# A change to a kernel

A Trainium2 kernel in Tile for eight cores. Each change is traced through the code before it is run; then its result is given, and at the end why.

## The inputs

From the reference program:

~~~python
kernel_name = 'mk_xattn_ffn_d2_seqx_r8_2553f0'
~~~

The reference program's inputs, by name, type and shape, before any split over the cores:

~~~text
x: bfloat16 [16, 64, 256]
ctx_512: bfloat16 [16, 64, 64]
L0_ffn_router_w: bfloat16 [8, 256]
L0_ffn_gate_w: bfloat16 [8, 512, 256]
L0_ffn_up_w: bfloat16 [8, 512, 256]
L0_ffn_down_w: bfloat16 [8, 256, 512]
L1_xattn_Wq: bfloat16 [2048, 256]
L1_xattn_w_kc_q: bfloat16 [16, 128, 192]
L1_xattn_w_kc_kv: bfloat16 [16, 128, 64]
L1_xattn_W_qr: bfloat16 [16, 192, 64]
L1_xattn_W_kr: bfloat16 [16, 64, 64]
L1_xattn_Wo: bfloat16 [256, 2048]
L1_ffn_weight: bfloat16 [256, 256]
L1_ffn_scale: bfloat16 [256]
L1_ffn_expert_masks: bfloat16 [32, 256, 256]
L1_ffn_router_w: bfloat16 [32, 256]
~~~

## The kernel

This version passes the check below. Parts that the changes do not touch are left out, as marked.

~~~python
import numpy as np
from concourse import mybir
F = mybir.dt.float32
B = mybir.dt.bfloat16
H = mybir.dt.float16
ALU = mybir.AluOpType
ACT = mybir.ActivationFunctionType
AX = mybir.AxisListType
EPS = 1e-5
RND = 1536.0
I16 = mybir.dt.int16
C8 = ("core_a", "core_b", "hbm")
# ... lines 13 to 28 left out
def _tables():
    ident = np.eye(128, dtype=np.float16)
    sel = np.zeros((128, 2, 2, 2, 64), np.float16)
    for kk in range(4):
        for half in range(2):
            for g in range(4):
                sel[32 * kk + kk * 8 + half * 4 + g, half, g // 2, g % 2, :] = 1
    s32 = np.arange(64, dtype=np.float32)
    def rope(dim):
        inv = (1.0 / 10000.0 ** (np.arange(0, dim, 2, dtype=np.float32) / dim)).astype(np.float32)
        f = s32[:, None] * inv[None, :]
        return np.repeat(np.sin(f), 2, axis=-1), np.repeat(np.cos(f), 2, axis=-1)
# ... lines 41 to 45 left out
    sk2 = sk.copy()
# ... lines 47 to 54 left out
    cen = np.full((128, 2, 257), -1.0 / 256.0, np.float16)
    for c in range(2):
        cen[np.arange(128), c, c * 128 + np.arange(128)] += 1
    cen[:, :, 256] = 1.0 / 256.0
    return ident, sel.reshape(128, 512), c2, rq.reshape(96, 1024), cen.reshape(128, 514)
def kernel(tc, ins, outs):
    nc = tc.nc
    with nc.allow_low_precision(reason="fp16/bf16 operands"):
        with tc.sbuf_pool(name="sb", bufs=1) as p, tc.sbuf_pool(name="wk", bufs=3) as wk, \
                tc.psum_pool(name="pa", bufs=4) as pa, tc.psum_pool(name="pb", bufs=3) as pb, \
                tc.psum_pool(name="ph", bufs=1) as ph:
            ET = mybir.EngineType
# ... lines 67 to 95 stand in the diff
        self.ops = {}
    def add(self, name, eng, fn, deps=(), reads=(), alloc=(), rel=0.0, boost=0.0):
        assert name not in self.ops
        self.ops[name] = fn
    def issue(self, engines, bank):
        for item in SCHEDULE.split():
            name, e, b = item.split("/")
# ... lines 103 to 105 left out
def _emit(tc, ins, outs, p, wk, pa, pb, ph):
    nc = tc.nc
    V, S, G, T = nc.vector, nc.scalar, nc.gpsimd, nc.tensor
# ... lines 109 to 116 left out
    def sb(shape, dt, name):
        cnt[0] += 1
        return p.tile(shape, dt, name=name, tag=f"{name}_{cnt[0]}")
    def w(shape, dt, name, tag=None):
        return wk.tile(shape, dt, name=name, tag=tag or name)
    def psA(shape, dt, name):
        return pa.tile(shape, dt, name=name, tag="A")
    def psB(shape, dt, name):
        return pb.tile(shape, dt, name=name, tag="B")
    def exchange(dst, stream):
        return tc.collective(replica_groups=GROUPS, shared_outs=[dst], sems=1, stream=stream)
    def send(cc, dst, src, kw=dict(repeat="R p f -> S p R f")):
        cc.remote_dma_broadcast_einops(dst, src, remote_sem=cc.sems[0], **kw)
        cc.wait_inc(cc.sems[0], 16, acquire=[dst])
    D = nc.sync.dma_start
    x = sb([128, 256], B, "x")
    D(out=x[:], in_=ins["x"][:].rearrange("b s d -> (b s) d"))
    ctx = sb([128, 2, 64], B, "ctx")
    cin = ins["ctx_512"][:].rearrange("b s d -> s b d")
    S.dma_start(out=ctx[0:64], in_=cin)
    identt = sb([128, 128], H, "ident")
    D(out=identt[:], in_=id_d[:])
    ident = identt[:]
    S.dma_start(out=ctx[64:128], in_=cin)
    wraw = {}
    for nm in ("gate", "up"):
        t = sb([128, 4, 256], B, nm + "_raw")
        D(out=t[:], in_=ins[f"L0_ffn_{nm}_w"][0].rearrange("(c p) d -> p c d", p=128))
        wraw[nm] = t
    sel = sb([128, 512], H, "sel")
    D(out=sel[:], in_=sel_d[:])
    wqr = sb([96, 2, 2, 64], B, "wqr")
    for half in range(2):
        D(out=wqr[:, half], in_=ins["L1_xattn_W_qr"][:, half * 96:(half + 1) * 96, :].rearrange("h q r -> q h r"))
    t = sb([128, 2, 512], B, "down_raw")
    D(out=t[:], in_=ins["L0_ffn_down_w"][0].rearrange("(c p) d -> p c d", p=128))
    wraw["down"] = t
    wkr = sb([64, 2, 64], B, "wkr")
    D(out=wkr[:], in_=ins["L1_xattn_W_kr"][:].rearrange("h d r -> d h r"))
    wq = sb([128, 2, 256], B, "wq")
    D(out=wq[:], in_=ins["L1_xattn_Wq"][:].rearrange("(h k) d -> k h d", k=128))
    kcq = sb([128, 2, 192], B, "kcq")
    D(out=kcq[:], in_=ins["L1_xattn_w_kc_q"][:].rearrange("h k q -> k h q"))
    kckv = sb([128, 2, 64], B, "kckv")
    D(out=kckv[:], in_=ins["L1_xattn_w_kc_kv"][:].rearrange("h k d -> k h d"))
    wo = sb([128, 2, 256], B, "wo")
    D(out=wo[:], in_=ins["L1_xattn_Wo"][:].rearrange("(c p) k -> p c k", p=128))
    cen = sb([128, 2, 257], H, "cen")
    D(out=cen[:], in_=cen_d[:].rearrange("p (c n) -> p c n", c=2))
    c2 = sb([128, 128], H, "c2")
    D(out=c2[:], in_=c2_d[:])
    rw0 = sb([8, 256], B, "rw0")
    D(out=rw0[:], in_=ins["L0_ffn_router_w"][:])
    fw = sb([128, 2, 256], B, "fw")
    D(out=fw[:], in_=ins["L1_ffn_weight"][:].rearrange("(c p) i -> p c i", p=128))
    fsc = sb([128, 256], B, "fsc")
    D(out=fsc[:], in_=ins["L1_ffn_scale"][:].partition_broadcast(128))
    rw1 = sb([32, 256], B, "rw1")
    D(out=rw1[:], in_=ins["L1_ffn_router_w"][:])
    rot_t = sb([96, 2, 512], H, "rot_t")
    D(out=rot_t[:], in_=rq_d[:].rearrange("q (a n) -> q a n", a=2))
    msk = sb([128, 4, 2, 256], B, "msk")
    D(out=msk[:], in_=ins["L1_ffn_expert_masks"][:].rearrange("e (c p) i -> p e c i", p=128))
# ... lines 180 to 183 left out
        for _ in range(n):
# ... lines 185 to 190 left out
    nm = sb([128, 32], H, "nm")
    V.memset(nm[:], 0.0)
# ... lines 193 to 202 left out
    NW = 1218
    wsend = sb([128, NW], H, "wsend")
    wall_ = sb([128, 8, NW], H, "wall_")
    cc1 = exchange(rcv[:], "x1")
    cc = cc1.__enter__()
# ... lines 208 to 212 left out
    V.tensor_scalar(ve0[:], mv[:, 1:2], EPS, None, ALU.add)
# ... lines 214 to 218 left out
    kbp = [psB([128, 2, 4, 64], H, "kbp") for _ in range(2)]
    for half in range(2):
        for b in range(2):
            for g in range(4):
                T.transpose(kbp[half][:, b, g], ctxz[:, b, half, g].rearrange("t k g d -> t (k g d)"), ident[0:64, 0:64])
# ... lines 224 to 227 left out
    S.copy(KB[:, 0], kbp[0][:])
    qT = sb([128, 2, 128], H, "qT")
    qp = psB([128, 2, 128], H, "qp")
    for half in range(2):
        T.transpose(qp[:, half], q0[:, half * 128:(half + 1) * 128], ident)
# ... lines 233 to 236 left out
    G.tensor_copy(identb[:], ident)
    identf = sb([128, 128], F, "identf")
    G.tensor_copy(identf[:], ident)
    nident = sb([128, 128], B, "nident")
    G.tensor_scalar(nident[:], ident, -1.0, 0.0, ALU.mult, ALU.add)
    ncen = sb([128, 2, 257], H, "ncen")
    G.tensor_scalar(ncen[:], cen[:], -1.0, 0.0, ALU.mult, ALU.add)
# ... lines 244 to 247 left out
    G.tensor_tensor(t2[:, :, 0:32], ctx[:, :, 32:64], c2[:, 64:96].unsqueeze(1).to_broadcast([128, 2, 32]), ALU.mult)
    G.tensor_tensor(t2[:, :, 32:64], ctx[:, :, 0:32], c2[:, 96:128].unsqueeze(1).to_broadcast([128, 2, 32]), ALU.mult)
    kvr = sb([128, 2, 64], H, "kvr")
    G.tensor_tensor(kvr[:], t1[:], t2[:], ALU.add)
    cols = sb([128, 3], F, "cols")
    def abs_sum(i, nmw):
# ... lines 254 to 260 stand in the diff
            for b in range(2):
                T.matmul(Sb[kk][64 * b:64 * b + 64, half], lhsT=qT[32 * kk:32 * kk + 32, half, 64 * b:64 * b + 64],
# ... lines 263 to 268 stand in the diff
    nth = sb([128, 3], F, "nth")
    def mean_abs(c0, c1_):
        totp = psB([128, 3], F, "totp")
        T.matmul(totp[:, c0:c1_], lhsT=ones[:], rhs=cols[:, c0:c1_], start=True, stop=True)
        return totp
    def thresholds(totp, c0, c1_):
        V.tensor_scalar(bw[:, c0:c1_], totp[:, c0:c1_], 1.0 / 131072.0, EPS, ALU.mult, ALU.max)
        V.tensor_scalar(th[:, c0:c1_], bw[:, c0:c1_], 0.5, None, ALU.mult)
# ... lines 277 to 287 stand in the diff
        V.tensor_copy(nmT[:], nmp[:])
        for kk in (2 * pr, 2 * pr + 1):
            st_ = psA([128, 4, 128], F, "s0")
            for hg in range(4):
                half, gp = hg // 2, hg % 2
                for b in range(2):
                    o_ = st_[:, hg, 64 * b:64 * b + 64]
                    T.matmul(o_, lhsT=KB[32 * kk:32 * kk + 32, half, b, 2 * gp:2 * gp + 2].rearrange("p g t -> p (g t)"),
                             rhs=qT[32 * kk:32 * kk + 32, half, 64 * b:64 * b + 64], start=True, stop=False,
                             tile_position=(32 * kk, 0))
                    T.matmul(o_, lhsT=sel[32 * kk:32 * kk + 32, hg * 128:(hg + 1) * 128],
                             rhs=nmT[32 * kk:32 * kk + 32, 64 * b:64 * b + 64], start=False, stop=True,
                             tile_position=(32 * kk, 0))
            S.activation(E0[:, kk], st_[:], ACT.Exp, scale=float(1.0 / np.sqrt(8.0)))
    tern = {}
    def compare(i, nmw):
        raw = wraw[nmw][:].rearrange("p a c -> p (a c)")
        pos = w([128, 1024], B, "pos", "rl")
        neg = w([128, 1024], B, "neg", "r2")
        V.tensor_scalar(pos[:], raw, th[:, i:i + 1], None, ALU.is_gt)
        V.tensor_scalar(neg[:], raw, nth[:, i:i + 1], None, ALU.is_lt)
        tern[nmw] = (pos, neg)
    wT = {}
    def transpose_weight(nmw):
        wt = sb([128, 1024], B, nmw + "T")
        pos, neg = tern[nmw]
        for j in range(2):
            wp = psB([128, 512], F, "wp")
            for c in range(4):
                o = c * 256 + j * 128
                T.matmul(wp[:, c * 128:(c + 1) * 128], lhsT=pos[:, o:o + 128], rhs=identb[:], start=True, stop=False)
                T.matmul(wp[:, c * 128:(c + 1) * 128], lhsT=neg[:, o:o + 128], rhs=nident[:], start=False, stop=True)
            S.copy(wt[:, j * 512:(j + 1) * 512], wp[:])
        wT[nmw] = wt
    def transpose_down():
        wt = sb([128, 4, 258], H, "downT")
        pos, neg = tern["down"]
        for ic in range(4):
            wp = psB([128, 257], F, "wp")
            for hc in range(2):
                o = hc * 512 + ic * 128
                T.matmul(wp[:], lhsT=pos[:, o:o + 128], rhs=cen[:, hc], start=hc == 0, stop=False)
# ... lines 330 to 336 stand in the diff
    for kk in range(4):
        for half in range(2):
            k = half * 4 + kk
            for gp in range(2):
                for b in range(2):
                    T.matmul(op_[64 * b:64 * b + 64, k * 2 + gp].rearrange("p a c -> p (a c)"),
                             lhsT=E0[:, kk, half * 2 + gp, 64 * b:64 * b + 64],
                             rhs=VB[:, b, k].rearrange("p a c -> p (a c)"), start=True, stop=True,
                             tile_position=(0, 64 * b))
# ... lines 346 to 350 left out
    def centre(a, b_, name):
        xs = sb([128, 256], F, name)
        sm_ = sb([128, 1], F, name + "sm")
        V.tensor_tensor_reduce(out=xs[:], in0=a, in1=b_, scale=1.0, scalar=0.0, op0=ALU.add, op1=ALU.add, accum_out=sm_[:])
        nmn = sb([128, 1], F, name + "nm")
        V.tensor_scalar(nmn[:], sm_[:], -1.0 / 256.0, None, ALU.mult)
        return xs, nmn
    def rstd(xc_, name, up=1.0):
        ssq = sb([128, 1], F, name + "sq")
        jk = w([128, 256], F, "sqj", "qb")
# ... lines 361 to 363 left out
        def finish():
            G.tensor_scalar(ve[:], ssq[:], 1.0 / 256.0, EPS / (up * up), ALU.mult, ALU.add)
            G.tensor_tensor(rs[:], ve[:], nhalf[:], ALU.pow)
        return rs, finish
    x1, nmean = centre(ao[:].rearrange("p h d -> p (h d)"), x[:], "x1")
    transpose_weight("gate")
    xc = sb([128, 256], F, "xc")
    V.tensor_scalar(xc[:], x1[:], nmean[:], None, ALU.add)
    M1 = sb([128, 1], F, "M1")
    V.tensor_reduce(M1[:], xc[:], axis=AX.X, op=ALU.max, apply_absolute_value=True)
# ... lines 374 to 380 stand in the diff
    mcl = sb([128, 1], F, "mcl")
    V.tensor_scalar(mcl[:], M1[:], float(EPS * np.sqrt(EPS)), 1.0 / 127.0, ALU.max, ALU.mult)
    rcl = sb([128, 1], F, "rcl")
    V.reciprocal(rcl[:], mcl[:])
    xq = sb([128, 256], H, "xq")
    V.tensor_scalar(xq[:], xc[:], rcl[:], RND, ALU.mult, ALU.add)
    xqp = psB([128, 2, 128], H, "xqp")
    for half in range(2):
        T.transpose(xqp[:, half], xq[:, half * 128:(half + 1) * 128], ident)
# ... lines 390 to 393 left out
    trp = psB([128, 2, 96], B, "trp")
# ... lines 395 to 398 left out
    trp2 = psB([128, 64], B, "trp2")
# ... lines 400 to 402 left out
    xcp = psB([128, 2, 128], F, "xcp")
# ... lines 404 to 407 left out
    rwp = psB([128, 2, 8], B, "rwp")
    for half in range(2):
        T.transpose(rwp[:, half], rw0[:, half * 128:(half + 1) * 128], identb[0:8, 0:8])
    rw0T = sb([128, 2, 8], F, "rw0T")
    V.tensor_copy(rw0T[:], rwp[:])
    woT = sb([128, 2, 258], H, "woT")
    for h in range(2):
        wop = psB([128, 257], F, "wop")
# ... lines 416 to 432 stand in the diff
        ap_ = psB([128, 384], F, "ap")
        for h in range(2):
            T.matmul(ap_[:, h * 192:(h + 1) * 192], lhsT=wq[:, h, c * 128:(c + 1) * 128], rhs=kcq[:, h], start=True, stop=True)
        S.copy(wsend[:, c * 384:(c + 1) * 384], ap_[:])
    def prep_m():
        mp = psB([128, 192], F, "mp")
        for h in range(2):
            T.matmul(mp[64 * h:64 * h + 64], lhsT=wkrT[64 * h:64 * h + 64], rhs=wqrT[64 * h:64 * h + 64], start=True, stop=True, tile_position=(64 * h, 64 * h))
        V.tensor_copy(wsend[:, 768:960], mp[:])
    def prep_v():
        vp = psB([128, 257], F, "vp")
        for h in range(2):
            T.matmul(vp[64 * h:64 * h + 64], lhsT=kckv[:, h], rhs=woT[:, h, 0:257], start=True, stop=True, tile_position=(0, 64 * h))
        V.tensor_copy(wsend[:, 960:1217], vp[:])
    mx8 = sb([128, 8], F, "mx8")
    nv1 = sb([128, 1], F, "nv1")
    e8 = sb([128, 8], F, "e8")
    cw = sb([128, 8], F, "cw")
    cs = sb([128, 1], F, "cs")
    rcs = sb([128, 1], F, "rcs")
    comb = sb([128, 8], F, "comb")
# ... lines 454 to 456 left out
        V.scalar_tensor_tensor(nv1[:], mx8[:, 0:1], -1.0, rs1[:], ALU.mult, ALU.mult)
    def combine_weights():
        S.activation(e8[:], lg[:], ACT.Exp, bias=nv1[:], scale=rs1[:])
        V.scalar_tensor_tensor(cw[:], lg[:], mx8[:, 1:2], e8[:], ALU.is_ge, ALU.mult, accum_out=cs[:])
        V.reciprocal(rcs[:], cs[:])
        V.tensor_scalar(comb[:], cw[:], rcs[:], None, ALU.mult)
# ... lines 463 to 472 stand in the diff
    yr = sb([128, 8, 258], B, "yr")
    G.memset(y[:, :, 257:258], 0.0)
    rcf = rcv[:, :, 256:258].bitcast(F).rearrange("p r o -> p (r o)")
    ga = sb([128, 8], F, "ga")
    V.tensor_scalar(ga[:], rcf, bw[:, 0:1], None, ALU.mult)
    ua = sb([128, 8], F, "ua")
    V.tensor_scalar(ua[:], rcf, bu127[:], None, ALU.mult)
    V.memset(wsend[:, 1217:1218], 0.0)
    P = _Ops()
    cls = [None]
    f = {}
    W_AT = 10.4
    def op(name, eng, deps=(), reads=(), alloc=(), rel=0.0, boost=0.0):
        def reg(fn):
            P.add(name, eng, fn, deps, reads, alloc, rel, boost)
            return fn
        return reg
    def copy(e, o_, i_):
        (S.copy if e is S else V.tensor_copy)(o_, i_)
    def psP(shape, dt, name):
        return (psA if cls[0] == "A" else psB)(shape, dt, name)
    def ffn_ops(r):
        def first(nm):
            def go(e):
                t = f[nm, r] = psP([128, 512], F, nm)
                for half in range(2):
                    T.matmul(t[:], lhsT=rcv[:, r, half * 128:(half + 1) * 128].bitcast(B), rhs=wT[nm][:, half * 512:(half + 1) * 512], start=half == 0, stop=half == 1)
            return go
        P.add(f"gate{r}", {"PE": .53}, first("gate"), deps=[f"up{r - 1}"] if r else [], alloc=["P"])
        P.add(f"up{r}", {"PE": .53}, first("up"), deps=[f"gate{r}"], alloc=["P"])
        @op(f"rl{r}", {"S": .57}, reads=[f"gate{r}"], alloc=["rl"])
        def _(e):
            f["rl", r] = w([128, 512], F, "rl")
            S.activation(f["rl", r][:], f["gate", r][:], ACT.Relu, scale=ga[:, r:r + 1])
        @op(f"r2{r}", {"S": .52}, reads=[f"rl{r}"], alloc=["r2"])
        def _(e):
            f["r2", r] = w([128, 512], F, "r2")
            S.activation(f["r2", r][:], f["rl", r][:], ACT.Square)
        @op(f"act{r}", {"V": .66}, reads=[f"up{r}", f"r2{r}"], alloc=["act"])
        def _(e):
            f["act", r] = w([128, 512], F, "act")
            V.scalar_tensor_tensor(f["act", r][:], f["up", r][:], ua[:, r:r + 1], f["r2", r][:], ALU.mult, ALU.mult)
        @op(f"mm{r}", {"V": .6}, reads=[f"act{r}"], alloc=["mm"])
        def _(e):
            f["mm", r] = w([128, 1], F, "mm")
            V.tensor_reduce(f["mm", r][:], f["act", r][:], axis=AX.X, op=ALU.max, apply_absolute_value=True)
        @op(f"vv{r}", {"V": .07}, reads=[f"mm{r}"], alloc=["vv"])
        def _(e):
            f["vv", r] = w([128, 1], F, "vv")
            V.tensor_scalar(f["vv", r][:], f["mm", r][:], 1.0 / 127.0, EPS, ALU.mult, ALU.max)
        @op(f"rv{r}", {"V": .07}, reads=[f"vv{r}"], alloc=["rv"])
        def _(e):
            f["rv", r] = w([128, 1], F, "rv")
            V.reciprocal(f["rv", r][:], f["vv", r][:])
        @op(f"tm{r}", {"V": .4, "G": .66}, reads=[f"act{r}", f"rv{r}"], alloc=["tm"])
        def _(e):
            f["tm", r] = w([128, 512], H, "tm")
            e.tensor_scalar(f["tm", r][:], f["act", r][:], f["rv", r][:], RND, ALU.mult, ALU.add)
        @op(f"ys{r}", {"G": .14}, reads=[f"vv{r}"], alloc=["ys"])
        def _(e):
            f["ys", r] = w([128, 1], F, "ys")
            G.tensor_tensor(f["ys", r][:], f["vv", r][:], bd127[:], ALU.mult)
        @op(f"T{r}", {"PE": .26}, deps=[f"D{r - 2}"] if r >= 2 else [], reads=[f"tm{r}"], alloc=["P"])
        def _(e):
            f["qtp", r] = psP([128, 512], H, "qtp")
            for ic in range(4):
                T.transpose(f["qtp", r][:, ic * 128:(ic + 1) * 128], f["tm", r][:, ic * 128:(ic + 1) * 128], ident)
        @op(f"qt{r}", {"V": .33}, reads=[f"T{r}"], alloc=["qt"])
# ... lines 541 to 547 stand in the diff
                T.matmul(f["yp", r][:], lhsT=f["qt", r][:, ic * 128:(ic + 1) * 128], rhs=wT["down"][:, ic, 0:257], start=ic == 0, stop=ic == 3)
        @op(f"y{r}", {"S": .36, "V": .36}, reads=[f"D{r}", f"ys{r}"], boost=(7 - r) * 2.0)
        def _(e):
            if e is S:
# ... lines 552 to 589 stand in the diff
    @op("cw", {"V": .14}, deps=["e8"])
    def _(e):
        V.scalar_tensor_tensor(cw[:], lg[:], mx8[:, 1:2], e8[:], ALU.is_ge, ALU.mult, accum_out=cs[:])
    @op("rcs", {"V": .07}, deps=["cw"])
    def _(e):
        V.reciprocal(rcs[:], cs[:])
    @op("comb", {"V": .13}, deps=["rcs"])
    def _(e):
# ... lines 598 to 614 stand in the diff
                f["kmp", r, h] = t = psP([96, 2, 2, 128], F, "kmp")
# ... lines 616 to 622 stand in the diff
    wpos = sb([128, 512], B, "wpos")
    wneg = sb([128, 512], B, "wneg")
    fwf = fw[:].rearrange("p c i -> p (c i)")
    P.add("wpos", {"V": .2}, lambda e: V.tensor_scalar(wpos[:], fwf, 0.25, None, ALU.is_gt))
    P.add("wneg", {"V": .2}, lambda e: V.tensor_scalar(wneg[:], fwf, -0.25, None, ALU.is_lt))
    wts = sb([128, 2, 256], B, "wts")
    Wall = [sb([128, 8, 1024], B, f"Wall{e}") for e in range(2)]
    wms = [sb([128, 1024], B, f"wm{e}") for e in range(2)]
    @op("wtp", {"PE": .53}, deps=["wpos", "wneg"], alloc=["P"])
    def _(e):
        f["wtp"] = wtp = psP([128, 2, 256], F, "wtp")
        for ic in range(2):
            for oc in range(2):
                o = oc * 256 + ic * 128
                T.matmul(wtp[:, ic, oc * 128:(oc + 1) * 128], lhsT=wpos[:, o:o + 128], rhs=identb[:], start=True, stop=False)
                T.matmul(wtp[:, ic, oc * 128:(oc + 1) * 128], lhsT=wneg[:, o:o + 128], rhs=nident[:], start=False, stop=True)
    @op("wts", {"V": .6}, reads=["wtp"])
    def _(e):
        V.tensor_tensor(wts[:], f["wtp"][:], fsc[:].unsqueeze(1).to_broadcast([128, 2, 256]), ALU.mult)
    for m in range(4):
        def go(e, m=m):
            f["mk", m] = t = psP([128, 2, 256], B, "mkp")
            for ic in range(2):
                for oc in range(2):
                    T.transpose(t[:, ic, oc * 128:(oc + 1) * 128], msk[:, m, oc, ic * 128:(ic + 1) * 128], identb[:])
        P.add(f"mk{m}", {"PE": .27}, go, deps=["wtp"], alloc=["P"])
        def go(e, m=m):
            V.tensor_tensor(wms[m // 2][:, (m % 2) * 512:(m % 2 + 1) * 512], f["mk", m][:].rearrange("p a c -> p (a c)"), wts[:].rearrange("p a c -> p (a c)"), ALU.mult)
        P.add(f"wm{m}", {"V": .34}, go, deps=["wts"], reads=[f"mk{m}"])
    for r in range(8):
        ffn_ops(r)
    @op("x2send", {"G": .1}, deps=[f"y{r}" for r in range(8)] + [f"diag{q}" for q in range(4)])
    def _(e):
        send(f["c2"], yr[:], y[:], dict(rearrange="R p S f -> S p R f"))
        f["cc2"].__exit__(None, None, None)
    for i in range(2):
        def go(e, i=i):
            f["wf", i] = exchange(Wall[i][:], f"wf{i}")
            f["wfc", i] = f["wf", i].__enter__()
        P.add(f"we{i}", {"G": .05}, go, deps=["x2send" if i == 0 else "wfs0"], rel=30.0 * i)
        def go(e, i=i):
            send(f["wfc", i], Wall[i][:], wms[i][:])
            f["wf", i].__exit__(None, None, None)
        P.add(f"wfs{i}", {"G": .3}, go, deps=[(f"we{i}", 2.4), f"wm{2 * i}", f"wm{2 * i + 1}"], rel=36.0 * i, boost=6.0 - 4 * i)
    h2t = sb([128, 256], H, "h2t")
    hT = sb([128, 2, 128], H, "hT")
    xc2 = sb([128, 256], F, "xc2")
    mean2 = sb([128, 1], F, "mean2")
    xc2u = sb([128, 256], F, "xc2u")
    GR = [(0, 1), (2, 3), (4, 5), (6,), (7,)]
    @op("x2p", {"PE": .9}, deps=[("x2send", 2.1)], alloc=["P"])
    def _(e):
        f["x2p"] = psP([128, 257], F, "x2p")
        for i in range(8):
            T.matmul(f["x2p"][:], lhsT=diag[:, i], rhs=yr[:, i, 0:257], start=i == 0, stop=i == 7)
    @op("h2t", {"V": .34}, reads=["x2p"])
    def _(e):
        V.scalar_tensor_tensor(h2t[:], f["x2p"][:, 0:256], 1.0 / UP, xcs[:], ALU.mult, ALU.add)
    @op("sq2", {"S": .4}, deps=["h2t"], alloc=["qb"])
    def _(e):
        f["rs2"], f["fin2"] = rstd(h2t[:], "l2", UP)
    @op("rs2", {"G": .7}, reads=["sq2"], boost=3.0)
    def _(e):
        f["fin2"]()
    @op("hp", {"PE": .13}, deps=["h2t"], alloc=["P"])
    def _(e):
        f["hp"] = psP([128, 2, 128], H, "hp")
        for half in range(2):
            T.transpose(f["hp"][:, half], h2t[:, half * 128:(half + 1) * 128], ident)
    @op("hT", {"V": .2}, reads=["hp"])
    def _(e):
        V.tensor_copy(hT[:], f["hp"][:])
    @op("xc2", {"V": .34}, reads=["x2p"], boost=6.0)
    def _(e):
        V.scalar_tensor_tensor(xc2[:], f["x2p"][:, 0:256], 1.0 / UP, xcs[:], ALU.mult, ALU.add)
    @op("mean2", {"V": .07}, reads=["x2p"], boost=6.0)
    def _(e):
        V.tensor_tensor(mean2[:], f["x2p"][:, 256:257], nmean[:], ALU.subtract)
    @op("xc2u", {"G": .36}, deps=["xc2"])
    def _(e):
        G.tensor_scalar(xc2u[:], xc2[:], UP, 0.0, ALU.mult, ALU.add)
# ... lines 704 to 708 left out
    def query_ops(r):
        @op(f"Q{r}", {"PE": .53}, deps=["hT"], alloc=["P"])
        def _(e):
            f["Q", r] = t = psP([96, 2, 2, 128], F, "qbp")
            for h in range(2):
                for half in range(2):
                    for c in range(2):
                        T.matmul(t[:, h, half], lhsT=Aall(c, r, h * 192 + half * 96, 96), rhs=hT[:, c], start=c == 0, stop=c == 1)
        @op(f"qb{r}", {"S": .48, "V": .6}, reads=[f"Q{r}"], alloc=["qb"])
        def _(e):
            f["qb", r] = w([96, 512], H, "qb")
            copy(e, f["qb", r][:], f["Q", r][:].rearrange("p h a t -> p (h a t)"))
        for i, nm in enumerate(("qc", "qs")):
            def go(e, i=i, nm=nm):
                f[nm, r] = t = p.tile([96, 2, 2, 128], H, name=nm, tag=f"{nm}{n_q[i] % 4}")
                n_q[i] += 1
                e.tensor_tensor(t[:].rearrange("p h a t -> p (h a t)"), f["qb", r][:], rot_t[:, i], ALU.mult)
            P.add(f"{nm}{r}", {"V": .34, "G": 1.11} if nm == "qs" else {"V": .34}, go, reads=[f"qb{r}"], alloc=[nm])
    def group_ops(g):
# ... lines 728 to 732 left out
        for j, r in enumerate(rs):
            def go(e, j=j, r=r):
                if j == 0:
                    f["sc", g] = psP([128, n, 2, 64], F, "sc")
                sc, qc, qs = f["sc", g], f["qc", r], f["qs", r]
                for h in range(2):
                    for b in range(2):
                        terms = [(qc, 0, 0), (qc, 1, 1), (qs, 1, 0), (qs, 0, 1)]
                        for i, (qq, a, kh) in enumerate(terms):
                            T.matmul(sc[64 * b:64 * b + 64, j, h], lhsT=qq[:, h, a, 64 * b:64 * b + 64], rhs=KM[:, h, r, kh, 64 * b:64 * b + 64],
                                     start=j == 0 and h == 0 and i == 0, stop=i == 3, tile_position=(0, 64 * b), skip_group_check=True)
# ... lines 744 to 746 left out
        def _(e):
            f["nx", g] = w([128, 2 * n], F, "nx")
            V.tensor_reduce(f["nx", g][:], f["sc", g][:].rearrange("p j h l -> p (j h) l"), axis=AX.X, op=ALU.max, negate=True)
        @op(f"NX{g}", {"PE": .4 if two else .25}, reads=[f"nx{g}", s0])
        def _(e):
            T.matmul(f["sc", g][:].rearrange("p j h l -> p (j h) l"), lhsT=identf[:], rhs=f["nx", g][:].unsqueeze(2).to_broadcast([128, 2 * n, 64]),
                     start=False, stop=True, skip_group_check=True)
        @op(f"exp{g}", {"S": .36 if two else .25}, deps=["rs2"], reads=[f"NX{g}", s0], alloc=["E"])
        def _(e):
            f["E", g] = w([128, 2 * n, 64], H, "E")
            S.activation(f["E", g][:], f["sc", g][:].rearrange("p j h l -> p (j h) l"), ACT.Exp, scale=f["rs2"][:])
        @op(f"sm{g}", {"V": .34 if two else .2}, reads=[f"exp{g}"], alloc=["sm"])
        def _(e):
            f["sm", g] = w([128, 2 * n], F, "sm")
            V.tensor_reduce(f["sm", g][:], f["E", g][:], axis=AX.X, op=ALU.add)
        @op(f"rsm{g}", {"V": .09}, reads=[f"sm{g}"], alloc=["rsm"])
        def _(e):
            f["rsm", g] = w([128, 2 * n], F, "rsm")
            V.reciprocal(f["rsm", g][:], f["sm", g][:])
        @op(f"En{g}", {"V": .34 if two else .2, "G": .57 if two else .35}, reads=[f"exp{g}", f"rsm{g}"], alloc=["En"])
        def _(e):
            f["En", g] = w([128, 2 * n, 64], H, "En")
            e.tensor_tensor(f["En", g][:], f["E", g][:], f["rsm", g][:].unsqueeze(2).to_broadcast([128, 2 * n, 64]), ALU.mult)
        @op(f"ep{g}", {"PE": .13 if two else .07}, reads=[f"En{g}"], alloc=["P"])
        def _(e):
            f["ep", g] = psP([128, n, 128], H, "ep")
            for j in range(n):
                T.transpose(f["ep", g][:, j], f["En", g][:, 2 * j:2 * j + 2].rearrange("p h l -> p (h l)"), ident)
        @op(f"ET{g}", {"S": .26 if two else .16, "V": .25 if two else .15}, reads=[f"ep{g}"], alloc=["ET"])
        def _(e):
            f["ET", g] = w([128, n, 128], H, "ET")
            copy(e, f["ET", g][:], f["ep", g][:])
        @op(f"cp{g}", {"PE": .2 if two else .13}, reads=[f"ET{g}"], alloc=["P"])
        def _(e):
            f["cp", g] = cp = psP([128, n, 2, 64], F, "cp")
            for j in range(n):
                for b in range(2):
                    for h in range(2):
                        T.matmul(cp[64 * h:64 * h + 64, j, b], lhsT=kvr[64 * h:64 * h + 64, b], rhs=f["ET", g][64 * h:64 * h + 64, j, 64 * b:64 * b + 64], start=True, stop=True, tile_position=(64 * h, 64 * h))
        @op(f"cT{g}", {"S": .26 if two else .16, "V": .34 if two else .2}, reads=[f"cp{g}"], alloc=["cT"])
        def _(e):
            f["cT", g] = w([128, n, 128], H, "cT")
            copy(e, f["cT", g][:], f["cp", g][:].rearrange("p j b s -> p j (b s)"))
        @op(f"ao{g}", {"PE": .13 * n}, reads=[f"cT{g}"], boost=(len(GR) - g) * 2.0)
        def _(e):
            for j, r in enumerate(rs):
                T.matmul(aop, lhsT=f["cT", g][:, j], rhs=wall_[:, r, 960:1217], start=n_ao[0] == 0, stop=n_ao[0] == 7)
                n_ao[0] += 1
# ... lines 795 to 798 left out
    rw1T = sb([128, 2, 32], B, "rw1T")
    @op("r1p", {"PE": .14}, alloc=["P"])
    def _(e):
        f["r1p"] = psP([128, 2, 32], B, "r1p")
        for half in range(2):
            T.transpose(f["r1p"][:, half], rw1[:, half * 128:(half + 1) * 128], identb[0:32, 0:32])
    @op("rw1T", {"S": .1}, reads=["r1p"])
    def _(e):
        S.copy(rw1T[:], f["r1p"][:])
    P.issue(dict(PE=T, V=V, S=S, G=G), cls)
    aop = hot[:, 0:257]
    OC = [(0, 128), (128, 64), (192, 64)]
    yp3 = [psA([128, 512], F, "y3") for _ in range(2)]
# ... lines 812 to 814 left out
    V.scalar_tensor_tensor(h3[:], aop[:, 0:256], 1.0 / UP, xc2[:], ALU.mult, ALU.add)
    rs3, rs3_fin = rstd(h3[:], "l3", UP)
    rs3_fin()
    h3p = psB([128, 2, 128], H, "h3p")
    for half in range(2):
        T.transpose(h3p[:, half], h3[:, half * 128:(half + 1) * 128], ident)
# ... lines 821 to 823 left out
    l3p = psB([128, 32], F, "l3p")
    for half in range(2):
        T.matmul(l3p[:], lhsT=h3T[:, half], rhs=rw1T[:, half], start=half == 0, stop=half == 1)
    heat(2, hx)
    mx3 = sb([128, 1], F, "mx3")
    V.tensor_reduce(mx3[:], l3p[:], axis=AX.X, op=ALU.max)
# ... lines 830 to 832 left out
    V.tensor_tensor(amean[:], aop[:, 256:257], mean2[:], ALU.add)
# ... lines 834 to 838 left out
    def pick(g):
        e, r0, n = CH[g]
        ohp = (psA if g % 3 == 2 else psB)([128, n, 128], F, "ohp")
        for j in range(n):
            eg = (r0 + j) * 4 + e
            T.matmul(ohp[:, j], lhsT=oh[:, eg:eg + 1].to_broadcast([128, 128]), rhs=ident, start=True, stop=True)
        ohb = w([128, n, 128], H, "ohb", "tm")
        S.copy(ohb[:], ohp[:])
        xm = w([128, 2, n, 128], H, "xm", ("rl", "r2", "act")[g % 3])
# ... lines 848 to 857 left out
    fin = [sb([128, n], B, f"fin{c0}") for c0, n in OC]
# ... lines 859 to 862 left out
    s3 = sb([128, 1], F, "s3")
    rs3s = sb([128, 1], F, "rs3s")
    tw = sb([128, 1], F, "tw")
    x3 = sb([128, 256], F, "x3")
    def route_weight():
        S.activation(e3[:], l3p[:], ACT.Exp, bias=nmx3[:], scale=rs3[:], accum_out=s3[:])
# ... lines 869 to 874 stand in the diff
        eng.dma_start(out=outr[:, :, c0:c0 + n], in_=fall[:, :, c0:c0 + n])
    for oc in range(len(OC)):
        c0, n = OC[oc]
        ccf = exchange(fall[:, :, c0:c0 + n], f"f{oc}")
        cc = ccf.__enter__()
        if oc == 2:
            yp3.append(psA([128, 512], F, "y3"))
# ... lines 882 to 884 left out
                pick(g + AH)
                if g + AH == NC_ - 1:
                    route_weight()
        V.scalar_tensor_tensor(fin[oc][:], yp3[oc][:, 0:n], tw[:], x3[:, c0:c0 + n], ALU.mult, ALU.add)
        send(cc, fall[:, :, c0:c0 + n], fin[oc][:])
        ccf.__exit__(None, None, None)
# ... lines 891 to 895 stand in the diff
~~~

## The check

Each version is built for the chip and then run in the instruction-level simulator with its race detector on. The run must end, and the outputs must be finite and agree with the reference within bounds. A version can fail by a data race, a semaphore race, a deadlock, NaN or inf, wrong values, a read of memory that it has not written, or a refusal by the build. The simulator fills memory that was never written with NaN and refuses most reads of bytes that still belong to an earlier tile. Tile gives a tile its slot at its first write; tiles of one tag take their slots in the order in which the code first writes them, while other ready work may be reordered; a deadlock over slots is found when the kernel is built.

## Change 1, to the kernel above

~~~diff
--- before.py
+++ after.py
@@ -67,29 +67,28 @@
             with tc.manual_schedule(engines={ET.PE, ET.DVE, ET.Activation, ET.Pool, ET.SP}):
                 _emit(tc, ins, outs, p, wk, pa, pb, ph)
 SCHEDULE = """
-vp/PE/A gate0/PE/A e8/S/- vs/V/- up0/PE/A rl0/S/rl cw/V/- wneg/V/- wsend/G/- gate1/PE/A rcs/V/- pos/V/rl r20/S/r2
-up1/PE/B comb/V/- neg/V/r2 rl1/S/rl diag2/G/- gate2/PE/B act0/V/act diag1/G/- dp2/PE/B r21/S/r2 wpos/V/- mm0/V/mm
-diag3/G/- dp3/PE/A rl2/S/rl act1/V/act dp0/PE/A diag0/G/- dT2/S/- dT3/S/- dp1/PE/A r22/S/r2 vv0/V/vv mm1/V/mm
-ys0/G/ys up2/PE/A dT0/S/- rv0/V/rv dT1/S/- vv1/V/vv gate3/PE/A tm0/G/tm rv1/V/rv act2/V/act up3/PE/B tm1/G/tm
-rl3/S/rl mm2/V/mm T0/PE/B r1p/PE/B ys1/G/ys r23/S/r2 gate4/PE/A qt0/V/qt vv2/V/vv rw1T/S/- T1/PE/A rv2/V/rv
-act3/V/act ys2/G/ys rl4/S/rl up4/PE/A tm2/G/tm gate5/PE/A qt1/V/qt r24/S/r2 mm3/V/mm D0/PE/A rl5/S/rl act4/V/act
-D1/PE/B y0/S/- up5/PE/B vv3/V/vv r25/S/r2 mm4/V/mm ys3/G/ys gate6/PE/B y1/S/- rv3/V/rv act5/V/act tm3/G/tm
-T2/PE/A rl6/S/rl up6/PE/A vv4/V/vv qt2/V/qt ys4/G/ys gate7/PE/A rv4/V/rv r26/S/r2 mm5/V/mm tm4/G/tm D2/PE/A
-rl7/S/rl vv5/V/vv act6/V/act T3/PE/B T4/PE/B y2/S/- rv5/V/rv up7/PE/B qt3/V/qt r27/S/r2 ys5/G/ys qt4/V/qt
-tm5/G/tm kvp/PE/A D3/PE/A mm6/V/mm kvT/S/- D4/PE/A act7/V/act y3/S/- K00/PE/A y4/S/- vv6/V/vv K20/PE/B mm7/V/mm
-ys6/G/ys K21/PE/B KM00/S/- K01/PE/A rv6/V/rv vv7/V/vv KM20/S/- tm6/V/tm T5/PE/A ys7/G/ys wtp/PE/B rv7/V/rv
-KM01/S/- qt5/V/qt tm7/G/tm T6/PE/A KM21/S/- wts/V/- D5/PE/A T7/PE/B qt6/V/qt y5/S/- mk0/PE/A qt7/V/qt D6/PE/A
-wm0/V/- D7/PE/B y6/S/- mk3/PE/B y7/V/- mk1/PE/A K60/PE/A wm3/V/- x2send/G/- K61/PE/B wm1/V/- we0/G/- KM60/S/-
-K41/PE/A mk2/PE/A KM61/S/- KM41/V/- K40/PE/B heat_a/PE/- KM40/V/- wm2/V/- x2p/PE/B heat_b/PE/- wfs0/G/- h2t/V/-
-mean2/V/- xc2/V/- sq2/S/qb hp/PE/A heat_c/PE/- hT/V/- xc2u/G/- Q1/PE/A rs2/G/- Q0/PE/B qb1/V/qb Q2/PE/A qb0/S/qb
-qc1/V/qc qs1/G/qs Q3/PE/B qb2/S/qb qc0/V/qc Q4/PE/A qs0/V/qs qc2/V/qc Q7/PE/B qb3/S/qb qs2/V/qs S0/PE/A qb4/S/qb
-qs3/G/qs qc3/V/qc S1/PE/- qb7/S/qb Q5/PE/A qc4/V/qc nx0/V/nx S2/PE/B qs4/G/qs qs7/V/qs qb5/S/qb Q6/PE/A qc7/V/qc
-S3/PE/- qc5/V/qc NX0/PE/- we1/G/- qs5/V/qs qb6/S/qb S4/PE/B nx1/V/nx exp0/S/E S5/PE/- qc6/V/qc qs6/G/qs NX1/PE/-
-nx2/V/nx S7/PE/A sm0/V/sm exp1/S/E NX2/PE/- nx4/V/nx rsm0/V/rsm S6/PE/B sm1/V/sm exp2/S/E En0/G/En NX4/PE/-
-nx3/V/nx rsm1/V/rsm sm2/V/sm NX3/PE/- exp4/S/E En1/G/En ep0/PE/A rsm2/V/rsm sm4/V/sm ET0/S/ET En2/G/En rsm4/V/rsm
-exp3/S/E ep1/PE/A cp0/PE/A ET1/S/ET En4/G/En sm3/V/sm ep2/PE/B cT0/S/cT rsm3/V/rsm cp1/PE/B wfs1/G/- ET2/S/ET
-En3/V/En ep4/PE/A ao0/PE/- cT1/S/cT ET4/V/ET ep3/PE/A cp2/PE/B cp4/PE/A ET3/V/ET ao1/PE/- cT2/S/cT cp3/PE/A
-cT4/S/cT ao2/PE/- cT3/S/cT ao4/PE/- ao3/PE/-
+gate0/PE/A wsend/G/- e8/S/- wpos/V/- up0/PE/A wneg/V/- rl0/S/rl cw/V/- rcs/V/- gate1/PE/A comb/V/- r20/S/r2
+diag3/G/- up1/PE/A rl1/S/rl gate2/PE/B diag1/G/- act0/V/act up2/PE/B r21/S/r2 diag2/G/- mm0/V/mm rl2/S/rl
+gate3/PE/B diag0/G/- act1/V/act up3/PE/A r22/S/r2 vv0/V/vv gate4/PE/A mm1/V/mm rl3/S/rl ys0/G/ys up4/PE/A
+rv0/V/rv act2/V/act rl4/S/rl tm0/G/tm gate5/PE/B r23/S/r2 vv1/V/vv mm2/V/mm up5/PE/A ys1/G/ys r24/S/r2 rv1/V/rv
+T0/PE/B act3/V/act rl5/S/rl tm1/G/tm gate6/PE/B vv2/V/vv qt0/V/qt up6/PE/A r25/S/r2 ys2/G/ys mm3/V/mm D0/PE/A
+rl6/S/rl rv2/V/rv act4/V/act T1/PE/B tm2/G/tm y0/S/- gate7/PE/B vv3/V/vv r26/S/r2 qt1/V/qt up7/PE/B ys3/G/ys
+rv3/V/rv mm4/V/mm rl7/S/rl tm3/G/tm D1/PE/A act6/V/act r27/S/r2 T2/PE/B K00/PE/B vv4/V/vv y1/S/- qt2/V/qt
+KM00/S/- mm6/V/mm ys4/G/ys act5/V/act vv6/V/vv rv4/V/rv D2/PE/A mm5/V/mm tm4/G/tm T3/PE/A rv6/V/rv vv5/V/vv
+y2/S/- K61/PE/A tm6/G/tm rv5/V/rv qt3/V/qt T4/PE/A KM61/S/- K01/PE/A act7/V/act tm5/G/tm D3/PE/A KM01/S/-
+qt4/V/qt K21/PE/A ys6/G/ys mm7/V/mm y3/S/- T5/PE/B D4/PE/B KM21/S/- ys5/G/ys qt5/V/qt T6/PE/B vv7/V/vv rv7/V/rv
+y4/S/- D5/PE/A tm7/V/tm ys7/G/ys qt6/V/qt K40/PE/A T7/PE/A y5/V/- KM40/S/- K20/PE/A qt7/V/qt D6/PE/B KM20/S/-
+D7/PE/B y6/S/- wtp/PE/B y7/S/- mk1/PE/A wts/V/- x2send/G/- K60/PE/A we0/G/- r1p/PE/A K41/PE/A KM60/S/- wm1/V/-
+mk0/PE/B rw1T/S/- mk2/PE/B KM41/S/- wm0/V/- mk3/PE/B heat_a/PE/- wm2/V/- wm3/V/- x2p/PE/A heat_b/PE/- wfs0/G/-
+h2t/V/- mean2/V/- xc2/V/- hp/PE/A heat_c/PE/- sq2/S/qb hT/V/- xc2u/G/- Q0/PE/A rs2/G/- Q1/PE/B qb0/S/qb Q5/PE/A
+qb1/S/qb qs0/V/qs Q2/PE/B qc0/V/qc qb5/S/qb qs1/G/qs qc1/V/qc Q4/PE/B qb2/S/qb qc5/V/qc S0/PE/A qs5/V/qs Q3/PE/A
+qb4/S/qb qc2/V/qc qs2/V/qs S1/PE/- qb3/S/qb Q7/PE/A qs4/V/qs qc4/V/qc Q6/PE/B qs3/V/qs qb7/S/qb nx0/V/nx S4/PE/A
+qb6/S/qb S5/PE/- qc3/V/qc NX0/PE/- qs7/G/qs qc7/V/qc S2/PE/B nx2/V/nx exp0/S/E S3/PE/- qs6/V/qs NX2/PE/- we1/G/-
+sm0/V/sm S7/PE/B nx1/V/nx exp2/S/E rsm0/V/rsm qc6/V/qc NX1/PE/- En0/G/En nx4/V/nx S6/PE/B sm2/V/sm exp1/S/E
+NX4/PE/- rsm2/V/rsm nx3/V/nx ep0/PE/A En2/G/En sm1/V/sm exp4/S/E NX3/PE/- ET0/S/ET rsm1/V/rsm sm4/V/sm exp3/S/E
+En1/V/En ep2/PE/A cp0/PE/A rsm4/V/rsm ET2/S/ET sm3/V/sm ep1/PE/A cT0/S/cT En4/G/En rsm3/V/rsm cp2/PE/B ET1/S/ET
+En3/V/En ao0/PE/- cT2/S/cT ep4/PE/B ep3/PE/A cp1/PE/B ET4/V/ET ao2/PE/- ET3/V/ET cT1/S/cT cp4/PE/A wfs1/G/-
+cp3/PE/A cT4/S/cT ao1/PE/- cT3/S/cT ao4/PE/- ao3/PE/-
 """
 class _Ops:
     def __init__(self):
@@ -254,7 +253,6 @@
         junk = w([128, 1024], B, "junk", "act")
         S.activation(junk[:], wraw[nmw][:].rearrange("p a c -> p (a c)"), ACT.Abs, accum_out=cols[:, i:i + 1])
     abs_sum(0, "gate")
-    abs_sum(1, "up")
     Sb = [psA([128, 2, 4, 64], F, "s0") for _ in range(4)]
     for kk in range(4):
         for half in range(2):
@@ -263,6 +261,14 @@
                          rhs=KB[32 * kk:32 * kk + 32, half, b].rearrange("p g t -> p (g t)"), start=True, stop=True,
                          tile_position=(32 * kk, 64 * b))
     heat(5)
+    s3c = sb([128, 8, 64], H, "s3c")
+    S.copy(s3c[:], Sb[3][:].rearrange("p h g t -> p (h g) t"))
+    h1 = sb([128, 8, 32], H, "h1")
+    G.tensor_tensor(h1[:], s3c[:, :, 0:32], s3c[:, :, 32:64], ALU.max)
+    h2 = sb([128, 8, 16], H, "h2")
+    G.tensor_tensor(h2[:], h1[:, :, 0:16], h1[:, :, 16:32], ALU.max)
+    abs_sum(1, "up")
+    abs_sum(2, "down")
     E0 = sb([128, 4, 4, 128], H, "E0")
     bw = sb([128, 3], F, "bw")
     th = sb([128, 3], F, "th")
@@ -277,11 +283,11 @@
         V.tensor_scalar(nth[:, c0:c1_], bw[:, c0:c1_], -0.5, None, ALU.mult)
     for pr in range(2):
         for kk in (2 * pr, 2 * pr + 1):
-            V.tensor_reduce(nm[:, kk * 8:kk * 8 + 8], Sb[kk][:].rearrange("p h g t -> p (h g) t"), axis=AX.X, op=ALU.max, negate=True)
+            V.tensor_reduce(nm[:, kk * 8:kk * 8 + 8], h2[:] if kk == 3 else Sb[kk][:].rearrange("p h g t -> p (h g) t"), axis=AX.X, op=ALU.max, negate=True)
         nm4 = sb([128, 4, 32], H, "nm4")
         V.tensor_copy(nm4[:], nm[:].unsqueeze(1).to_broadcast([128, 4, 32]))
         if pr == 1:
-            totp01 = mean_abs(0, 2)
+            totp = mean_abs(0, 3)
         nmp = psB([128, 128], H, "nmp")
         T.transpose(nmp[:], nm4[:].rearrange("p a c -> p (a c)"), ident)
         nmT = sb([128, 128], H, "nmT")
@@ -330,7 +336,11 @@
                 T.matmul(wp[:], lhsT=neg[:, o:o + 128], rhs=ncen[:, hc], start=False, stop=hc == 1)
             S.copy(wt[:, ic, 0:257], wp[:])
         wT["down"] = wt
-    thresholds(totp01, 0, 2)
+    thresholds(totp, 0, 3)
+    bd127 = sb([128, 1], F, "bd127")
+    G.tensor_scalar(bd127[:], bw[:, 2:3], 1.0 / 127.0, 0.0, ALU.mult, ALU.add)
+    bu127 = sb([128, 1], F, "bu127")
+    G.tensor_scalar(bu127[:], bw[:, 1:2], 127.0, 0.0, ALU.mult, ALU.add)
     compare(0, "gate")
     compare(1, "up")
     op_ = psB([128, 16, 2, 9], F, "o0")
@@ -374,7 +384,6 @@
     rs1, rs1_fin = rstd(xc[:], "l1")
     rs1_fin()
     transpose_weight("up")
-    abs_sum(2, "down")
     UP = 64.0
     xcs = sb([128, 256], F, "xcs")
     G.tensor_scalar(xcs[:], xc[:], 1.0 / UP, 0.0, ALU.mult, ALU.add)
@@ -416,17 +425,12 @@
         for c in range(2):
             T.matmul(wop[:], lhsT=wo[:, c, h * 128:(h + 1) * 128], rhs=cen[:, c], start=c == 0, stop=c == 1)
         S.copy(woT[:, h, 0:257], wop[:])
+    compare(2, "down")
     lgp = psB([128, 8], F, "lgp")
     for half in range(2):
         T.matmul(lgp[:], lhsT=xcT[:, half], rhs=rw0T[:, half], start=half == 0, stop=half == 1)
     lg = sb([128, 8], F, "lg")
     V.tensor_copy(lg[:], lgp[:])
-    totp2 = mean_abs(2, 3)
-    thresholds(totp2, 2, 3)
-    bd127 = sb([128, 1], F, "bd127")
-    V.tensor_scalar(bd127[:], bw[:, 2:3], 1.0 / 127.0, None, ALU.mult)
-    bu127 = sb([128, 1], F, "bu127")
-    V.tensor_scalar(bu127[:], bw[:, 1:2], 127.0, None, ALU.mult)
     def Aall(c, r, lo, n):
         return wall_[:, r, c * 384 + lo:c * 384 + lo + n]
     def prep_a(c):
@@ -463,10 +467,20 @@
     def combine_diag(q):
         G.tensor_tensor(diag[:, 2 * q:2 * q + 2], ident.unsqueeze(1).to_broadcast([128, 2, 128]),
                         comb[:, 2 * q:2 * q + 2].unsqueeze(2).to_broadcast([128, 2, 128]), ALU.mult)
+    kvT = sb([128, 128], H, "kvT")
+    def key_t():
+        kvp = psB([128, 128], F, "kvp")
+        for b in range(2):
+            for d in range(2):
+                T.matmul(kvp[64 * d:64 * d + 64, 64 * b:64 * b + 64], lhsT=kvr[64 * d:64 * d + 64, b], rhs=ident[64 * d:64 * d + 64, 64 * d:64 * d + 64], start=True, stop=True, tile_position=(64 * d, 64 * d))
+        S.copy(kvT[:], kvp[:])
     combine_max()
     prep_a(0)
+    prep_m()
     prep_a(1)
-    prep_m()
+    prep_v()
+    key_t()
+    transpose_down()
     ccw = exchange(wall_[:], "wa")
     cc = ccw.__enter__()
     y = sb([128, 8, 258], B, "y")
@@ -541,7 +555,7 @@
         def _(e):
             f["qt", r] = w([128, 512], B, "qt")
             V.tensor_scalar(f["qt", r][:], f["qtp", r][:], RND, 127.0, ALU.subtract, ALU.min)
-        @op(f"D{r}", {"PE": .53}, deps=[f"dT{i}" for i in range(4)], reads=[f"qt{r}"], alloc=["P"])
+        @op(f"D{r}", {"PE": .53}, reads=[f"qt{r}"], alloc=["P"])
         def _(e):
             f["yp", r] = psP([128, 257], F, "yp")
             for ic in range(4):
@@ -552,38 +566,12 @@
                 S.activation(y[:, r, 0:257], f["yp", r][:], ACT.Copy, scale=f["ys", r][:])
             else:
                 V.tensor_scalar(y[:, r, 0:257], f["yp", r][:], f["ys", r][:], None, ALU.mult)
-    @op("vp", {"PE": .24}, alloc=["P"], boost=25.0)
-    def _(e):
-        f["vp"] = vp = psP([128, 257], F, "vp")
-        for h in range(2):
-            T.matmul(vp[64 * h:64 * h + 64], lhsT=kckv[:, h], rhs=woT[:, h, 0:257], start=True, stop=True, tile_position=(0, 64 * h))
-    @op("vs", {"V": .33}, reads=["vp"], boost=25.0)
-    def _(e):
-        V.tensor_copy(wsend[:, 960:1217], f["vp"][:])
-    @op("wsend", {"G": .3}, deps=["vs"], boost=25.0)
+    @op("wsend", {"G": .3}, boost=25.0)
     def _(e):
         send(cc, wall_[:], wsend[:])
         ccw.__exit__(None, None, None)
         f["cc2"] = exchange(yr[:], "x2")
         f["c2"] = f["cc2"].__enter__()
-    dt_ = sb([128, 4, 258], H, "downT")
-    wT["down"] = dt_
-    for nm, tag, o_ in (("pos", "rl", ALU.is_gt), ("neg", "r2", ALU.is_lt)):
-        def go(e, nm=nm, tag=tag, o_=o_):
-            f[nm] = w([128, 1024], B, nm, tag)
-            V.tensor_scalar(f[nm][:], wraw["down"][:].rearrange("p a c -> p (a c)"), (th if nm == "pos" else nth)[:, 2:3], None, o_)
-        P.add(nm, {"V": .4}, go, alloc=[tag])
-    for ic in range(4):
-        def go(e, ic=ic):
-            f["dp", ic] = wp = psP([128, 257], F, "wp")
-            for hc in range(2):
-                o = hc * 512 + ic * 128
-                T.matmul(wp[:], lhsT=f["pos"][:, o:o + 128], rhs=cen[:, hc], start=hc == 0, stop=False)
-                T.matmul(wp[:], lhsT=f["neg"][:, o:o + 128], rhs=ncen[:, hc], start=False, stop=hc == 1)
-        P.add(f"dp{ic}", {"PE": .53}, go, reads=["pos", "neg"], alloc=["P"])
-        def go(e, ic=ic):
-            copy(e, dt_[:, ic, 0:257], f["dp", ic][:])
-        P.add(f"dT{ic}", {"S": .27, "V": .33}, go, reads=[f"dp{ic}"])
     @op("e8", {"S": .29}, boost=10.0)
     def _(e):
         S.activation(e8[:], lg[:], ACT.Exp, bias=nv1[:], scale=rs1[:])
@@ -598,17 +586,7 @@
         V.tensor_scalar(comb[:], cw[:], rcs[:], None, ALU.mult)
     for q in range(4):
         P.add(f"diag{q}", {"G": .57}, lambda e, q=q: combine_diag(q), deps=["comb"])
-    kvT = sb([128, 128], H, "kvT")
     KM = sb([96, 2, 8, 2, 128], H, "KM")
-    @op("kvp", {"PE": .17}, alloc=["P"])
-    def _(e):
-        f["kvp"] = kvp = psP([128, 128], F, "kvp")
-        for b in range(2):
-            for d in range(2):
-                T.matmul(kvp[64 * d:64 * d + 64, 64 * b:64 * b + 64], lhsT=kvr[64 * d:64 * d + 64, b], rhs=ident[64 * d:64 * d + 64, 64 * d:64 * d + 64], start=True, stop=True, tile_position=(64 * d, 64 * d))
-    @op("kvT", {"S": .16}, reads=["kvp"])
-    def _(e):
-        S.copy(kvT[:], f["kvp"][:])
     for r in range(0, 8, 2):
         for h in range(2):
             def go(e, r=r, h=h):
@@ -616,7 +594,7 @@
                 for rr in range(2):
                     for half in range(2):
                         T.matmul(t[:, rr, half], lhsT=wall_[64 * h:64 * h + 64, r + rr, 768 + half * 96:768 + (half + 1) * 96], rhs=kvT[64 * h:64 * h + 64], start=True, stop=True, tile_position=(64 * h, 0))
-            P.add(f"K{r}{h}", {"PE": .27}, go, deps=["kvT", "wsend"], alloc=["P"], rel=W_AT)
+            P.add(f"K{r}{h}", {"PE": .27}, go, deps=["wsend"], alloc=["P"], rel=W_AT)
             def go(e, r=r, h=h):
                 copy(e, KM[:, h, r:r + 2], f["kmp", r, h][:])
             P.add(f"KM{r}{h}", {"S": .48, "V": .6}, go, reads=[f"K{r}{h}"])
@@ -869,6 +847,7 @@
         V.reciprocal(rs3s[:], s3[:])
         V.tensor_tensor(tw[:], rs3s[:], rs3[:], ALU.mult)
         V.scalar_tensor_tensor(x3[:], aop[:, 0:256], amean[:], xc2u[:], ALU.add, ALU.add)
+    late = sb([128, 1], F, "late")
     outr = out[:].rearrange("(r b) s d -> (b s) r d", r=8)
     def store(eng, oc):
         c0, n = OC[oc]
@@ -891,5 +870,6 @@
         if oc == 0:
             store(nc.sync, 0)
         if oc == 2:
+            S.copy(late[:], fin[2][:, 0:1])
             store(S, 1)
             store(nc.sync, 2)
~~~

### Trace

1. Hunks in order.
- SCHEDULE: `vp vs pos neg dp0-3 dT0-3 kvp kvT` leave, and the rest is reordered. PSUM tags A (4) and B (3) and all `wk` tags (3 each) see a new order.
- `abs_sum(1)` and `abs_sum(2)` move after `heat(5)`; new tiles `s3c`, `h1`, `h2`.
- The reduce for kk == 3 reads `h2`; one `totp` covers columns 0:3.
- `thresholds(totp, 0, 3)`, then `bd127` and `bu127` on G; the old `abs_sum(2)`, `totp2` and V versions go.
- `compare(2, "down")` is added after the `woT` loop.
- `key_t`, `prep_v` and `transpose_down` run before `ccw`.
- `D{r}` and `K` lose deps; the `vp`, `vs`, `pos`, `neg`, `dp`, `dT`, `kvp`, `kvT` ops go.
- `late` is allocated, and `S.copy(late[:], fin[2][:, 0:1])` precedes `store(S, 1)`.

2. Is the tree maximum right? `s3c[:]` is [128,8,64] H, 8 groups of 64 from `Sb[3]` viewed "p (h g) t". `h1` takes max of t and t+32 for t in 0..31; `h2` takes t and t+16 for 0..15; the reduce gives [128,8] into `nm[:, 24:32]`. All 64 entries are covered. Rounding to fp16 is monotonic and `nm` is fp16 already, so the maximum of rounded scores equals the rounded maximum. The values are unchanged.

3. Operand legality. S reads `Sb[3]` from PSUM. G touches only SBUF (`s3c`, `h1`, `h2`), and the Trainium skill's GPSIMD page forbids only PSUM there and lists elementwise max among work it can do slowly. `h1` and `h2` are on the same partitions throughout, so each Q7 core reads what it wrote itself. `bd127` and `bu127` on G read `bw`, in SBUF. Legal.

4. Who writes the statistics? `cols[:, 0]`, `[1]`, `[2]` come from the three `abs_sum` calls, all before `T.matmul(totp[:, c0:c1_], lhsT=ones[:], rhs=cols[:, c0:c1_])` with 0:3, so no NaN column enters. ACT order is abs gate, s3c, abs up, abs down, then the exps. The PE work for `Sb` needs none of the later ACT work, so there is no cycle. `totp` takes one B slot and `nmp` another, as `totp01` did. `th`, `nth` and `bw` are written 0:3 before any compare.

5. Tags of `compare(2)`: pos is on "rl" and neg on "r2", the third tile of each tag after gate and up. Their readers in `transpose_weight("gate")` and `("up")` are emitted earlier. `transpose_down` reads the down pair before `rl0` and `r20`. Junk tiles on "act" have no reader.

6. Does `transpose_down` equal the removed `dp`/`dT`? It has offsets `hc * 512 + ic * 128`, `cen[:, hc]` with pos and `ncen[:, hc]` with neg, start at hc == 0 and stop on the second neg. `S.copy(wt[:, ic, 0:257], wp[:])` fills four slices and `wT["down"] = wt`. D reads `wT["down"][:, ic, 0:257]`, exactly what is written. Each `wp` has its copy directly behind it, so three B slots suffice.

7. Is `wsend` complete? `prep_a(0)` and `prep_a(1)` write 0:768, `prep_m` 768:960, `prep_v` 960:1217, the memset 1217:1218; NW is 1218. All precede the issue of `send(cc, wall_[:], wsend[:])`. `cc` at that point is from `ccw.__enter__()`, since the later rebinding in the output loop comes after `P.issue`. `prep_v` reads `woT[:, h, 0:257]`, copied above it.

8. `key_t`: b, d in 0..1 write all four 64×64 blocks of `kvp`, and the copy is whole. `kvT` is then read by the K ops. `kvr` was written by G long before. The lost dep strings do not matter: `add` stores only `self.ops[name] = fn`, and order comes from SCHEDULE.

9. Is a needed name missing? The K ops present are 00, 61, 01, 21, 40, 20, 60, 41, each with its KM; T, D, y, qt 0..7 are all there; wm0-3, mk0-3, Q, qb, qc, qs 0..7, and five groups of nx through ao. None of the removed names remain. Lines 103-105 of `issue` are left out and not guessed.

10. PSUM slots over the new order, counting live tiles.
- Start of A: gate0, up0; rl0 frees gate0; gate1, up1 make three; rl1 and act0 leave up1.
- Middle of A: at D0 up4, up5, up6, D0 are four, the limit; act4 and y0 then leave up5, up6.
- B at K00: up7, T2, K00 are three, the limit; qt2 and KM00 free two. At T5/D4 B holds two.
- End of phase: mk1, K60, r1p, K41 fill A after D5, K40, T7, K20 have been drained; KM60, wm1, rw1T, KM41 empty it before x2p.
- Attention: S2, S7, S6 put three scores in B; A holds none of them by then, and ep0 takes A.
No allocation exceeds the slots with readers still to be emitted.

11. SBUF tags of the FFN. "act" order is 0,1,2,3,4,6,5,7: tm0 precedes act3, tm1 precedes act4, tm3 precedes act6; at act5 the live ones are 4, 6, 5; tm4 and tm6 precede act7. "ys" order is 0,1,2,3,4,6,5,7: y0 precedes ys3, y1 ys4, y2 ys6, y3 ys5, y4 ys7, at most three live. "vv" at vv7: ys6 and ys5 are both earlier. "rv", "tm", "qt", "r2" stay at three or fewer.

12. Single-slot `qc{n%4}` tags. qc order is 0,1,5,2,4,3,7,6: qc4 reuses qc0's slot after S0, qc3 qc1's after S1, qc7 qc5's after S5, qc6 qc2's after S2. qs order is 0,1,5,2,4,3,7,6 with the same pairs, and each S is earlier. "qb" peaks at 3, 7, 6, three live. "E" at exp3 holds 1, 4, 3, since En0 and En2 came first.

13. Order inside groups: S0 before S1, S4 before S5, S2 before S3, S6 and S7 alone, so each `sc` bank's first matmul has start. `ao` runs 0,2,1,4,3, and `n_ao` gives start on the first and stop on the eighth matmul regardless of order.

14. Exchanges on G: wsend, x2send, we0, wfs0, we1, wfs1. x2send follows y0-y7 and all four diag; wfs0 follows wm0 and wm1; wfs1 follows wm2 and wm3. The K ops follow wsend, whose `wait_inc(..., acquire=[dst])` guards `wall_`.

15. `late` reads `fin[2]`, written by V just above under oc == 2; the send only reads `fin[2]` too. `late` has no reader. It delays the ACT queue before `store(S, 1)`, whose data comes from the oc == 1 exchange, so nothing circular arises. Space grows by under 2 KiB; the total cannot be formed.

16. Weighing: no fault found. The riskiest new access is D0 reading `wT["down"]` with no schedule op behind it, closed by `wT["down"] = wt` in `transpose_down()`, called before `P.issue`. The remaining doubt is in the left-out lines and in slot behaviour at the full A and B points. The forecast is a pass.

Verdict before the run: it passes the check (chance of passing: 88 in 100).

### Result

The version was refused by the build.

~~~text
AssertionError: tensor_tensor on nc.gpsimd: max with in0 dt.float16, in1 dt.float16 and out dt.float16 has no Pool-engine datapath: with a floating-point out the Pool engine runs only pow, or add, subtract and mult on floating-point inputs (neuron-cc: NCC_IBIR766 "the Pool engine only supports pow/add/subtract/mult for float TensorTensor", or NCC_IXCG966 / NCC_IXCG083 when in0 is a 32- or 64-bit integer); use nc.vector.tensor_tensor
~~~

## Trying a fix

The build names a `tensor_tensor` on `nc.gpsimd` with `max`, both inputs and the output float16: the Pool engine runs only pow, add, subtract and mult on floating-point operands. `s3c`, `h1` and `h2` are all allocated as H, and the added lines `G.tensor_tensor(h1[:], ...)` and `G.tensor_tensor(h2[:], ...)` both pass `ALU.max`. The first is enough to raise the assertion; the second has the same slip. Step 3 judged both legal because they stay in SBUF, which is only one of the conditions. A repair has to supply an engine that takes a float maximum. The message names `nc.vector.tensor_tensor`, and `V` keeps the ScalarE copy, the two halvings and the short reduce. The other printed Pool `tensor_tensor` calls use mult, add or pow, so they stay.

~~~diff
--- before.py
+++ after.py
@@ -265,7 +265,7 @@
     S.copy(s3c[:], Sb[3][:].rearrange("p h g t -> p (h g) t"))
     h1 = sb([128, 8, 32], H, "h1")
-    G.tensor_tensor(h1[:], s3c[:, :, 0:32], s3c[:, :, 32:64], ALU.max)
+    V.tensor_tensor(h1[:], s3c[:, :, 0:32], s3c[:, :, 32:64], ALU.max)
     h2 = sb([128, 8, 16], H, "h2")
-    G.tensor_tensor(h2[:], h1[:, :, 0:16], h1[:, :, 16:32], ALU.max)
+    V.tensor_tensor(h2[:], h1[:, :, 0:16], h1[:, :, 16:32], ALU.max)
     abs_sum(1, "up")
     abs_sum(2, "down")
~~~

Both maxima leave the Pool engine, so the assertion has no line left to raise it. VectorE now waits for `s3c` before its first reduce of `Sb[0]`; `s3c` needs only the PE scores in `Sb[3]`, so no cycle forms. No tile or slot is added and the inputs share start partitions. What remains is a fault that the early refusal hid, in the new PSUM slot order or the SBUF total; the printed order shows none, so a pass is likely. Chance of passing: 84 in 100.

The patched version passed the check.

The run confirms that the refusal came from the maxima on the Pool engine and that the check finds no second fault behind it; the patched version was not run on a chip. The patch cures the fault. It gives up the part that Pool was to take: `V` now does all the folding and waits for the `s3c` copy before reducing `Sb[0]`. Placing both lines just before the kk == 3 reduce would avoid that early wait.

## Why change 1 failed

The deciding rule comes from the build: whether Pool accepts an elementwise op depends on the ALU op together with the dtypes, not only on where the operands lie. The Trainium skill's "GPSIMD Engine Reference" compares engines for elementwise max, which is advice on speed. Before the change these scores were safe because `V.tensor_reduce` took every maximum straight from `Sb[kk]`, so Pool had no part in it.

On a chip. The build refuses this version, so no program exists and nothing reaches a chip.

The trace in hindsight. Step 3 went wrong: "the Trainium skill's GPSIMD page forbids only PSUM there and lists elementwise max among work it can do slowly." It checked the memory of the operands and then took a row of speed advice for a statement of legality. "Legal." was closed without testing the op and the dtype against what Pool can run. The printed code gave a hint: every other printed `G.tensor_tensor` is mult, add or pow, and each other printed max stands on `V`.

Step 2's arithmetic holds, and the patched version still relies on it, with both foldings on `V`. Step 16 named D0 reading `wT["down"]` as the riskiest new access; the new Pool op deserved that place. The slot recounts in steps 10 to 12 agree with the schedule, which the patched version keeps.

To carry over. When a change puts an elementwise `tensor_tensor` on the Pool engine, check the ALU op together with the dtypes: with a floating-point out, only pow, or add, subtract and mult on floating-point inputs, are accepted. A performance table that lists an op for an engine does not show that the build accepts it.
